# A change to a kernel

A Trainium2 kernel in raw Bass for eight cores. Each change is traced through the code before it is run; then its result is given, and at the end why.

## The inputs

From the reference program:

~~~python
kernel_name = 'mk_seq_preln_d1_jaxref_1024_8058e7'
def setup_inputs(seed: int = 0):
    np.random.seed(seed)
    _w = jnp.asarray
    def _L0_attn_setup():
        import jax, jax.numpy as jnp
        import numpy as np
        import math
        HIDDEN = 1024
        HEADS = 16
        HEAD_DIM = HIDDEN // HEADS
        NUM_FEATURES = 64
        B, N = (4, 4096)
        def _feature_map(x, rf):
            proj = jnp.einsum('bhnd,fd->bhnf', x, rf) / jnp.sqrt(jnp.float32(NUM_FEATURES))
            norm = jnp.linalg.norm(x, axis=-1, keepdims=True)
            return jnp.exp(proj - norm)
        key = jax.random.key(seed)
        ks = jax.random.split(key, 5)
        x = jax.random.normal(ks[0], (B, N, HIDDEN), dtype=jnp.float32)
        w_qkv = jax.random.normal(ks[1], (3 * HIDDEN, HIDDEN), dtype=jnp.float32) / math.sqrt(HIDDEN)
        w_out = jax.random.normal(ks[2], (HIDDEN, HIDDEN), dtype=jnp.float32) / math.sqrt(HIDDEN)
        b_out = jnp.zeros((HIDDEN,), dtype=jnp.float32)
        random_features = jax.random.normal(ks[3], (NUM_FEATURES, HEAD_DIM), dtype=jnp.float32)
        return {'x': x, 'w_qkv': w_qkv, 'w_out': w_out, 'b_out': b_out, 'random_features': random_features}
    _L0_attn_in = _L0_attn_setup()
    def _L0_ffn_setup():
        import jax, jax.numpy as jnp
        import numpy as np
        HIDDEN = 1024
        INTER = 4096
        key = jax.random.key(seed)
        k1, k2, k3, k4, k5 = jax.random.split(key, 5)
        hidden_states = jax.random.normal(k1, (4, 2048, HIDDEN), dtype=jnp.float32)
        W1 = jax.random.normal(k2, (HIDDEN, INTER), dtype=jnp.float32) * (1.0 / np.sqrt(HIDDEN))
        b1 = jax.random.normal(k3, (INTER,), dtype=jnp.float32) * 0.02
        W2 = jax.random.normal(k4, (INTER, HIDDEN), dtype=jnp.float32) * (1.0 / np.sqrt(INTER))
        b2 = jax.random.normal(k5, (HIDDEN,), dtype=jnp.float32) * 0.02
        return {'hidden_states': hidden_states, 'W1': W1, 'b1': b1, 'W2': W2, 'b2': b2}
    _L0_ffn_in = _L0_ffn_setup()
    _d = {
        "L0_attn_x": _L0_attn_in["x"],
        "L0_attn_w_qkv": _L0_attn_in["w_qkv"],
        "L0_attn_w_out": _L0_attn_in["w_out"],
        "L0_attn_b_out": _L0_attn_in["b_out"],
        "L0_attn_random_features": _L0_attn_in["random_features"],
        "L0_ffn_W1": _L0_ffn_in["W1"],
        "L0_ffn_b1": _L0_ffn_in["b1"],
        "L0_ffn_W2": _L0_ffn_in["W2"],
        "L0_ffn_b2": _L0_ffn_in["b2"],
    }
    _x0 = _d["L0_attn_x"]
    _d["L0_attn_x"] = jax.random.normal(jax.random.fold_in(jax.random.key(seed), 1), (8, 2048, 1024), dtype=_x0.dtype)
    del _x0
    return _d
~~~

## The kernel

This version passes the check below. Parts that the changes do not touch are left out, as marked.

~~~python
import math
import numpy as np
from contextlib import ExitStack
import concourse.bass as bass
import concourse.mybir as mybir
from concourse.bass_utils import run_bass_kernel_spmd
F32 = mybir.dt.float32
BF16 = mybir.dt.bfloat16
AF = mybir.ActivationFunctionType
OP = mybir.AluOpType
NCORES = 8
D = 1024
T = 2048
INTER = 4096
NT = T // 128
NC = 4
def build_nc():
    nc = bass.Bass("TRN2", target_bir_lowering=False)
    x_h = nc.dram_tensor("x", [T, D], F32, kind="ExternalInput").ap()
    wq_h = nc.dram_tensor("wq", [2 * 128, 4096], F32, kind="ExternalInput").ap()
    wk_h = nc.dram_tensor("wk", [8 * 128, 1024], F32, kind="ExternalInput").ap()
    wv_h = nc.dram_tensor("wv", [2 * 128, 4096], F32, kind="ExternalInput").ap()
    wo_h = nc.dram_tensor("wo", [2 * 128, 4096], F32, kind="ExternalInput").ap()
    w1_h = nc.dram_tensor("w1", [8 * 128, 4096], F32, kind="ExternalInput").ap()
    w2_h = nc.dram_tensor("w2", [8 * 128, 4096], F32, kind="ExternalInput").ap()
    id_h = nc.dram_tensor("ident", [128, 128], F32, kind="ExternalInput").ap()
    rf2_h = nc.dram_tensor("rf2", [128, 128], F32, kind="ExternalInput").ap()
    obk_h = nc.dram_tensor("obk", [128, 128], F32, kind="ExternalInput").ap()
    nqw_h = nc.dram_tensor("nqw", [128, 64], F32, kind="ExternalInput").ap()
    exp_h = nc.dram_tensor("expf", [128, 1024], F32, kind="ExternalInput").ap()
    bout_h = nc.dram_tensor("bout", [128, 1024], F32, kind="ExternalInput").ap()
    b1_h = nc.dram_tensor("b1", [128, 32], F32, kind="ExternalInput").ap()
    b2_h = nc.dram_tensor("b2", [128, 1024], F32, kind="ExternalInput").ap()
    out_h = nc.dram_tensor("out", [T, D], F32, kind="ExternalOutput").ap()
    es = ExitStack()
    with es:
        def sbuf(n, sh, dt, stack=es):
            return stack.enter_context(nc.sbuf_tensor(n, sh, dt))
        def sem(n):
            return es.enter_context(nc.semaphore(n))
        xr = sbuf("xr", [128, NT * 1024], F32)
        uT = sbuf("uT", [128, NC * 4096], BF16)
        cst = sbuf("cst", [128, 4], F32)
        b1s = sbuf("b1_sb", [128, 32], F32)
        bias = sbuf("bias_rows", [128, 1024], F32)
        ident = sbuf("ident_bf", [128, 128], BF16)
        rf2b = sbuf("rf2_bf", [128, 128], BF16)
        obkb = sbuf("obk_bf", [128, 128], BF16)
        onec = sbuf("onec_bf", [128, 8], BF16)
        nqwb = sbuf("nqw_bf", [128, 64], BF16)
        expfb = sbuf("expf_bf", [128, 1024], BF16)
        ssb = sbuf("s_sb", [128, 8], F32)
        bnst = [sbuf(f"bnst{i}", [128, 12], F32) for i in range(2)]
        mv = sbuf("mv", [128, 2 * 32], F32)
        lnv = sbuf("lnv", [128, 32], F32)
        rstd = sbuf("rstd", [128, 32], F32)
        nkl = sbuf("nkl", [128, 64], F32)
        nk = [sbuf(f"nk{i}", [128, 64], F32) for i in range(NC)]
        ub = [sbuf(f"ub{i}", [128, 1024], BF16) for i in range(2)]
        esq = ExitStack()
        kb2 = sbuf("k2", [128, 4096], BF16, esq)
        kqa = sbuf("ksq_a", [128, 4096], BF16, esq)
        esq.close()
        wqb = sbuf("wq_bf", [128, 8192], BF16)
        esw = ExitStack()
        kb0 = sbuf("k0", [128, 4096], BF16, esw)
        kb1 = sbuf("k1", [128, 4096], BF16, esw)
        esw.close()
        wob = sbuf("wo_bf", [128, 8192], BF16)
        esx = ExitStack()
        wkb = sbuf("wk_bf", [128, 8192], BF16, esx)
        wvb = sbuf("wv_bf", [128, 8192], BF16, esx)
        esx.close()
        esx = ExitStack()
        qp = [sbuf(f"qp{i}", [128, 4096], BF16, esx) for i in range(2)]
        kvb = sbuf("KV_bf", [128, 1024], BF16, esx)
        scols = sbuf("s_cols", [128, 256], BF16, esx)
        rE = sbuf("rE", [128, 512], F32, esx)
        rL = sbuf("rL", [128, 512], F32, esx)
        rRb = sbuf("rRb", [128, 512], BF16, esx)
        ubx = [sbuf(f"ubx{i}", [128, 1024], BF16, esx) for i in range(2)]
        esx.close()
        w2c = [sbuf(f"w2_c{i}", [128, 4096], BF16) for i in range(2)]
        h_odd = sbuf("h_odd", [128, 8192], BF16)
        esy = ExitStack()
        kb3 = sbuf("k3", [128, 4096], BF16, esy)
        kqb = sbuf("ksq_b", [128, 4096], BF16, esy)
        esy.close()
        w2a = [sbuf(f"w2_a{i}", [128, 4096], BF16) for i in range(2)]
        esz = ExitStack()
        kpre = [sbuf(f"kpre{i}", [128, 1024], F32, esz) for i in range(2)]
        kp = [sbuf(f"kp{i}", [128, 1024], BF16, esz) for i in range(2)]
        vb = [sbuf(f"v{i}", [128, 1024], BF16, esz) for i in range(2)]
        esz.close()
        w1a = [sbuf(f"w1_a{i}", [128, 4096], BF16) for i in range(2)]
        ub2 = ub + ubx
# ... lines 97 to 100 left out
        W2s = [w2a, w2c]
        esp = ExitStack()
        Tb = [esp.enter_context(nc.psum_tensor(f"T{i}", [128, 1024], BF16)) for i in range(8)]
        esp.close()
        PP = [es.enter_context(nc.psum_tensor(f"P{i}", [128, 1024], F32)) for i in range(4)]
        def bank(i):
            return PP[i // 2][:, (i % 2) * 512:(i % 2 + 1) * 512]
        TBK = [2 + n % 2 for n in range(16)]
        m_x = [sem(f"x_in{g}") for g in range(NT)]
        m_id, m_rf, m_ob, m_nw, m_ex, m_b1, m_bo, m_b2 = [
            sem(n + "_in") for n in ("ident", "rf", "obk", "nqw", "expf", "b1", "bout", "b2")]
        m_wk = [sem(f"wk_in{i}") for i in range(8)]
        m_wv = [sem(f"wv_in{i}") for i in range(2)]
        m_wq = [sem(f"wq_in{i}") for i in range(2)]
        m_wo = [sem(f"wo_in{i}") for i in range(2)]
        m_w1 = [sem(f"w1_in{i}") for i in range(8)]
        m_w2 = [sem(f"w2_in{i}") for i in range(8)]
        m_tr = [sem(f"tr_in{c}") for c in range(NC)]
        m_out = sem("out_done")
        p_t, p_k, p_nk, p_v, p_p, p_kv, p_ks = [
            sem("pe_" + n) for n in ("tr", "k", "nk", "v", "projk", "kv", "ksum")]
        p_q, p_pj, p_nq, p_den, p_rb, p_m, p_wo, p_h, p_o = [
            sem("pe_" + n) for n in ("q", "projq", "nq", "den", "rb", "m", "wo", "h", "o")]
        a_lnv, a_rs, a_ut, a_k, a_nkl, a_nk, a_kp, a_v, a_kvb, a_q, a_qp, a_rl, a_re, a_rE, a_rn, a_rr, a_m, a_h = [
            sem("act_" + n) for n in ("lnv", "rstd", "uT", "k", "nkl", "nk", "kp", "v", "kvb", "q", "qp", "rl",
                                      "re", "rE", "rn", "rr", "m", "h")]
        a_warm = sem("act_table")
        d_id = sem("dve_ident")
        d_init, d_bn, d_mv, d_u, d_sk, d_kpre, d_ss, d_kz, d_kvb, d_sc, d_sq, d_rD, d_qs, d_m, d_x, d_o = [
            sem("dve_" + n) for n in ("init", "bn", "mv", "u", "sqk", "kpre", "ksum", "kvzero", "kvb", "scols",
                                      "sqq", "rD", "qs", "m", "x", "o")]
        d_b1, d_b2 = sem("dve_bout"), sem("dve_b2")
        N_INIT = 4
        def xt(g):
            return xr[:, g * 1024:(g + 1) * 1024]
        def sp_prog(s):
            def xload(g):
                s.dma_start(out=xt(g), in_=x_h[g * 128:(g + 1) * 128, :]).then_inc(m_x[g], 16)
            for g in range(4):
                xload(g)
            s.wait_ge(m_wk[0], 16)
            for g in range(4, 8):
                xload(g)
            s.wait_ge(m_wk[6], 16)
            for g in range(8, 16):
                xload(g)
            s.wait_ge(d_id, 1)
            s.dma_start(out=bias[:], in_=bout_h).then_inc(m_bo, 16)
            s.dma_start(out=b1s[:], in_=b1_h).then_inc(m_b1, 16)
            s.wait_ge(d_b1, 16)
            s.dma_start(out=bias[:], in_=b2_h).then_inc(m_b2, 16)
            for g in range(NT):
                c = g // 4
                if g % 4 == 0:
                    s.wait_ge(p_q, c * 8 + 8)
                s.wait_ge(d_u, 16 + g + 1)
                s.dma_start(out=uT[:, c * 4096:(c + 1) * 4096].rearrange("p (d t) -> p d t", d=8)
                            [:, :, (g % 4) * 128:(g % 4 + 1) * 128], in_=ub2[g % 4][:],
                            transpose=True).then_inc(m_tr[c], 16)
            for n in range(15):
                s.wait_ge(d_o, 48 + n + 1)
                s.dma_start(out=out_h[n * 128:(n + 1) * 128, :], in_=xt(n)).then_inc(m_out, 16)
            for r in range(2):
                s.wait_ge(d_o, 64 + r)
                s.dma_start(out=out_h[15 * 128:16 * 128, r * 512:(r + 1) * 512],
                            in_=xr[:, 15 * 1024 + r * 512:15 * 1024 + (r + 1) * 512]).then_inc(m_out, 16)
            s.wait_ge(m_out, 17 * 16)
        def pool_prog(g):
            def load(out, in_, s):
                g.dma_start(out=out, in_=in_).then_inc(s, 16)
# ... lines 171 to 179 left out
            load(nqwb[:], nqw_h, m_nw)
            g.wait_ge(p_nk, 3)
            load(wqb[:, 4096:8192], wq_h[128:256, :], m_wq[1])
            g.wait_ge(p_p, 8)
            for i in range(2):
                load(wob[:, i * 4096:(i + 1) * 4096], wo_h[i * 128:(i + 1) * 128, :], m_wo[i])
            g.wait_ge(p_p, 12)
            load(wqb[:, 0:4096], wq_h[0:128, :], m_wq[0])
            def w1(i, dst):
                load(dst, w1_h[i * 128:(i + 1) * 128, :], m_w1[i])
            def w2(i, dst):
                load(dst, w2_h[i * 128:(i + 1) * 128, :], m_w2[i])
            g.wait_ge(p_ks, 16)
            for i in range(2):
                w1(i, W1s[0][i][:])
            g.wait_ge(p_pj, 32)
            g.wait_ge(p_nq, 4)
            for i in range(2):
                w2(i, W2s[0][i][:])
            g.wait_ge(p_wo, 16)
            g.wait_ge(m_tr[3], 64)
            for i in range(2):
                w1(2 + i, W1s[1][i])
                w2(2 + i, W2s[1][i][:])
            for gp in range(2, 4):
                g.wait_ge(p_h, (gp - 1) * 16)
                for i in range(2):
                    w1(2 * gp + i, W1s[gp % 2][i][:] if gp % 2 == 0 else W1s[1][i])
                g.wait_ge(p_o, (gp - 1) * 16)
                for i in range(2):
                    w2(2 * gp + i, W2s[gp % 2][i][:])
        def pe_prog(t):
            free = {}
            def take(*banks):
                for b in banks:
                    for s, v in free.get(b, ()):
                        t.wait_ge(s, v)
            def tr(n):
                b = TBK[n]
                take(b)
                t.wait_ge(d_u, n + 1)
                for dc in range(8):
                    ins = t.transpose(Tb[b][:, dc * 128:(dc + 1) * 128], ub[n % 2][:, dc * 128:(dc + 1) * 128],
                                      ident[:])
                ins.then_inc(p_t, 1)
                free[b] = [(a_ut, n + 1)]
            def kgroup(c, j):
                b = j % 2
                take(b)
                if c == 0:
                    t.wait_ge(m_wk[j], 16)
                if j == 0:
                    t.wait_ge(a_ut, 4 * c + 4)
                for dc in range(8):
                    ins = t.matmul(bank(b), wkb[:, (j * 8 + dc) * 128:(j * 8 + dc + 1) * 128],
                                   uT[:, c * 4096 + dc * 512:c * 4096 + (dc + 1) * 512], start=dc == 0, stop=dc == 7)
                ins.then_inc(p_k, 1)
                free[b] = [(a_k, c * 8 + j + 1)]
            def nkprod(c, b):
                take(b)
                if c == 0:
                    t.wait_ge(m_ob, 16)
                t.wait_ge(d_sk, c * 8 + 8)
                for s4 in range(4):
                    for j in range(8):
                        ins = t.matmul(bank(b)[:, s4 * 16:(s4 + 1) * 16],
                                       kq[c % 2][:, j * 512 + s4 * 128:j * 512 + (s4 + 1) * 128],
                                       obkb[:, 16 * j:16 * (j + 1)], start=j == 0, stop=j == 7)
                ins.then_inc(p_nk, 1)
                free[b] = [(a_nkl, c + 1)]
            def vprod(g):
                c, s4 = g // 4, g % 4
                for r in range(2):
                    b = 4 + r
                    take(b)
                    for dc in range(8):
                        if g == 0 and r == 0 and dc % 4 == 0:
                            t.wait_ge(m_wv[dc // 4], 16)
                        ins = t.matmul(bank(b), uT[:, c * 4096 + dc * 512 + s4 * 128:
                                                   c * 4096 + dc * 512 + (s4 + 1) * 128],
                                       wvb[:, dc * 1024 + r * 512:dc * 1024 + (r + 1) * 512],
                                       start=dc == 0, stop=dc == 7)
                    ins.then_inc(p_v, 1)
                    free[b] = [(a_v, 2 * g + r + 1)]
            def projk(g):
                c, s4 = g // 4, g % 4
                take(2, 3)
                if g == 0:
                    t.wait_ge(m_rf, 16)
                t.wait_ge(a_k, c * 8 + 8)
                for p in range(8):
                    ins = t.matmul(PP[1][:, p * 128:(p + 1) * 128],
                                   kb[c][:, p * 512 + s4 * 128:p * 512 + (s4 + 1) * 128], rf2b[:],
                                   start=True, stop=True)
                ins.then_inc(p_p, 1)
                free[2] = free[3] = [(d_kpre, g + 1)]
            def kvks(g, b):
                t.wait_ge(a_kp, g + 1)
                t.wait_ge(a_v, 2 * g + 2)
                for p in range(8):
                    ins = t.matmul(PP[3][:, p * 128:(p + 1) * 128], vb[g % 2][:, p * 128:(p + 1) * 128],
                                   kp[g % 2][:, p * 128:(p + 1) * 128],
                                   start=g == 0 and p % 4 == 0, stop=g == NT - 1, skip_group_check=True)
                ins.then_inc(p_kv, 1)
                take(b)
                for p in range(8):
                    ins = t.matmul(bank(b)[:, p:p + 1], kp[g % 2][:, p * 128:(p + 1) * 128], onec[:, 0:1],
                                   start=True, stop=True)
                ins.then_inc(p_ks, 1)
                free[b] = [(d_ss, g + 1)]
            def kstage(c):
                for j in range(8):
                    kgroup(c, j)
                    if c >= 1 and j == 1:
                        nkprod(c - 1, 4)
                    if c == 0 and j in (2, 4, 6, 7):
                        tr(4 + (2, 4, 6, 7).index(j))
                    elif 0 < c < 3 and j % 2 == 0:
                        tr(4 * (c + 1) + j // 2)
            def sstage(c):
                for s4 in range(4):
                    g = 4 * c + s4
                    vprod(g)
                    if g == 0:
                        nkprod(3, 0)
                    projk(g)
                    if g > 0:
                        kvks(g - 1, 1)
            def projq(c, p):
                b = 2 + p % 2
                take(b)
                t.wait_ge(a_q, c * 8 + p + 1)
                t.matmul(bank(b), rf2b[:], q_c[:, p * 512:(p + 1) * 512], start=True, stop=True).then_inc(p_pj, 1)
                free[b] = [(a_qp, c * 8 + p + 1)]
            def nqprod(c):
                take(2)
                if c == 0:
                    t.wait_ge(m_nw, 16)
                t.wait_ge(d_sq, c * 8 + 8)
                for a in range(2):
                    for i in range(4):
                        p = 2 * i + a
                        ins = t.matmul(bank(2)[32 * i:32 * (i + 1), :], nqwb[:, 32 * a:32 * (a + 1)],
                                       sqq[:, p * 512:(p + 1) * 512], start=a == 0, stop=a == 1,
                                       tile_position=(0, 32 * i))
                ins.then_inc(p_nq, 1)
                free[2] = [(a_rl, c + 1)]
            def den(c):
                take(3)
                t.wait_ge(a_qp, c * 8 + 8)
                if c == 0:
                    t.wait_ge(d_sc, 4)
                for a in range(2):
                    for i in range(4):
                        p = 2 * i + a
                        ins = t.matmul(bank(3)[32 * i:32 * (i + 1), :], scols[:, 32 * p:32 * (p + 1)],
                                       qp[c % 2][:, p * 512:(p + 1) * 512], start=a == 0, stop=a == 1,
                                       tile_position=(0, 32 * i))
                ins.then_inc(p_den, 1)
                free[3] = [(d_rD, c + 1)]
            def rb(c, p):
                b = 4 + p % 2
                take(b)
                if p == 0:
                    if c == 0:
                        t.wait_ge(m_ex, 16)
                    t.wait_ge(a_rr, c + 1)
                t.matmul(bank(b), expfb[:, p * 128:(p + 1) * 128], rRb[:], start=True, stop=True).then_inc(p_rb, 1)
                free[b] = [(d_qs, c * 8 + p + 1)]
            def mprod(p):
                take(6, 7)
                if p == 0:
                    t.wait_ge(a_kvb, 1)
                    t.wait_ge(d_kvb, 1)
                if p % 4 == 0:
                    t.wait_ge(m_wo[p // 4], 16)
                for r in range(2):
                    ins = t.matmul(bank(6 + r), kvb[:, p * 128:(p + 1) * 128],
                                   wob[:, p * 1024 + r * 512:p * 1024 + (r + 1) * 512], start=True, stop=True)
                ins.then_inc(p_m, 1)
                free[6] = free[7] = [(a_m, p + 1), (d_m, p + 1)]
            def wo(g, lo):
                c, s4 = g // 4, g % 4
                take(lo, lo + 1)
                if s4 == 0:
                    t.wait_ge(d_qs, c * 8 + 8)
                    if c == 0:
                        t.wait_ge(a_m, 8)
                        t.wait_ge(d_m, 8)
                for p in range(8):
                    for r in range(2):
                        ins = t.matmul(bank(lo + r), qp[c % 2][:, p * 512 + s4 * 128:p * 512 + (s4 + 1) * 128],
                                       wob[:, p * 1024 + r * 512:p * 1024 + (r + 1) * 512], start=p == 0, stop=p == 7)
                ins.then_inc(p_wo, 1)
                free[lo] = free[lo + 1] = [(d_x, g + 1)]
            def qstage(c):
                for j in range(8):
                    b = j % 2
                    take(b)
                    if c == 0 and j % 4 == 0:
                        t.wait_ge(m_wq[j // 4], 16)
                    for dc in range(8):
                        ins = t.matmul(bank(b), wqb[:, (j * 8 + dc) * 128:(j * 8 + dc + 1) * 128],
                                       uT[:, c * 4096 + dc * 512:c * 4096 + (dc + 1) * 512],
                                       start=dc == 0, stop=dc == 7)
                    ins.then_inc(p_q, 1)
                    free[b] = [(a_q, c * 8 + j + 1)]
                    if j > 0:
                        projq(c, j - 1)
                    if c == 0:
                        if j == 0:
                            kvks(NT - 1, 4)
                            free[6] = free[7] = [(a_kvb, 1), (d_kvb, 1)]
                        if j >= 3:
                            mprod(j - 3)
                    elif c == 1:
                        if j == 0:
                            den(0)
                        if j < 3:
                            mprod(5 + j)
                        if j >= 4:
                            rb(0, 2 * (j - 4))
                            rb(0, 2 * (j - 4) + 1)
                    else:
                        if 3 <= j <= 6:
                            rb(c - 1, 2 * (j - 3))
                            rb(c - 1, 2 * (j - 3) + 1)
                if c < 2:
                    projq(c, 7)
                    nqprod(c)
            def wostage(c):
                for s4 in range(4):
                    wo(4 * c + s4, 4 + 2 * (s4 % 2))
                    if s4 == 0 and c > 0:
                        projq(c + 1, 7)
                        nqprod(c + 1)
                    if s4 == 1:
                        den(c + 1)
            def ffn1(gp, th, ic):
# ... lines 419 to 426 left out
                for dc in range(8):
                    for r in range(2):
                        ch = 2 * th + r
                        ins = t.matmul(bank(lo + r), w[:, (ic % 4) * 1024 + dc * 128:(ic % 4) * 1024 + (dc + 1) * 128],
                                       uT[:, ch * 4096 + dc * 512:ch * 4096 + (dc + 1) * 512],
                                       start=dc == 0, stop=dc == 7)
                ins.then_inc(p_h, 1)
                free[lo] = free[lo + 1] = [(a_h, (gp * 2 + th) * 8 + ic + 1)]
            def ffn2(gp, th, s8):
# ... lines 436 to 445 left out
                for r, i in order:
# ... lines 447 to 451 left out
                    if last and i == 7:
                        ins.then_inc(p_o, 1)
                if not last:
                    ins.then_inc(p_o, 1)
                free[lo] = free[lo + 1] = [(d_o, blk * 8 + s8 + 1)]
            t.wait_ge(d_id, 1)
            for n in range(4):
                tr(n)
            t.wait_ge(d_init, N_INIT)
            for c in range(NC):
                kstage(c)
# ... lines 463 to 482 left out
        def act_prog(s):
            def ln(n):
                s.wait_ge(d_mv, n + 1)
                s.activation(out=lnv[:, n:n + 1], in_=mv[:, 2 * n + 1:2 * n + 2], func=AF.Ln,
                             bias=cst[:, 0:1]).then_inc(a_lnv, 1)
                s.wait_ge(a_lnv, n + 1)
                s.activation(out=rstd[:, n:n + 1], in_=lnv[:, n:n + 1], func=AF.Exp, scale=-0.5).then_inc(a_rs, 1)
            def ut(n):
                c, s4 = n // 4, n % 4
                s.wait_ge(p_t, n + 1)
                s.copy(out=uT[:, c * 4096:(c + 1) * 4096].rearrange("p (d t) -> p d t", d=8)[:, :, s4 * 128:
                                                                                              (s4 + 1) * 128],
                       in_=Tb[TBK[n]].ap().rearrange("p (d t) -> p d t", d=8)).then_inc(a_ut, 1)
            def kcopy(c, j):
                s.wait_ge(p_k, c * 8 + j + 1)
                s.copy(out=kb[c][:, j * 512:(j + 1) * 512], in_=bank(j % 2)).then_inc(a_k, 1)
            def nkrows(c):
                s.wait_ge(p_nk, c + 1)
                if c > 0:
                    s.wait_ge(a_nk, c)
                s.activation(out=nkl[:], in_=bank(4 if c < 3 else 0)[:, 0:64], func=AF.Ln).then_inc(a_nkl, 1)
                s.wait_ge(a_nkl, c + 1)
                s.activation(out=nk[c][:], in_=nkl[:], func=AF.Exp, scale=0.5).then_inc(a_nk, 1)
            def kstage(c):
                n0 = 4 * (c + 1)
                for j in range(8):
                    if 0 < c < 3 and j == 0:
                        ln(n0 + 1)
                    kcopy(c, j)
                    if c == 0:
                        if j in (0, 2, 4):
                            ln(n0 + j // 2)
                        if j in (2, 4, 6):
                            ut(n0 + j // 2 - 1)
                        if j == 7:
                            ln(n0 + 3)
                            ut(n0 + 3)
                            ln(n0 + 4)
                        continue
                    if j == 1:
                        nkrows(c - 1)
                    if c < 3:
                        if j == 0:
                            ut(n0)
                        elif j == 2:
                            ln(n0 + 2)
                            ut(n0 + 1)
                        elif j == 4:
                            ln(n0 + 3)
                            ut(n0 + 2)
                        elif j == 6:
                            if c < 2:
                                ln(n0 + 4)
                            ut(n0 + 3)
            def sstage(c):
                for s4 in range(4):
                    g = 4 * c + s4
                    for r in range(2):
                        s.wait_ge(p_v, 2 * g + r + 1)
                        if g >= 2:
                            s.wait_ge(p_kv, g - 1)
                        s.copy(out=vb[g % 2][:, r * 512:(r + 1) * 512], in_=bank(4 + r)).then_inc(a_v, 1)
                    if g == 0:
                        nkrows(3)
                    s.wait_ge(d_kpre, g + 1)
                    if g >= 2:
                        s.wait_ge(p_ks, g - 1)
                    s.activation(out=kp[g % 2][:], in_=kpre[g % 2][:], func=AF.Exp).then_inc(a_kp, 1)
            def qcopy(c, j):
                s.wait_ge(p_q, c * 8 + j + 1)
                s.copy(out=q_c[:, j * 512:(j + 1) * 512], in_=bank(j % 2)).then_inc(a_q, 1)
            def qexp(c, p):
                s.wait_ge(p_pj, c * 8 + p + 1)
                s.activation(out=qp[c % 2][:, p * 512:(p + 1) * 512], in_=bank(2 + p % 2), func=AF.Exp,
                             scale=0.125).then_inc(a_qp, 1)
            def mcopy(p):
                s.wait_ge(p_m, p + 1)
                s.copy(out=wob[:, p * 1024:p * 1024 + 512], in_=bank(6)).then_inc(a_m, 1)
            def rows(c):
                s.wait_ge(p_nq, c + 1)
                if c > 0:
                    s.wait_ge(a_rn, c)
                s.activation(out=rE[:], in_=bank(2), func=AF.Ln).then_inc(a_rl, 1)
                s.wait_ge(a_rl, c + 1)
                s.activation(out=rL[:], in_=rE[:], func=AF.Exp, scale=0.5).then_inc(a_re, 1)
                s.wait_ge(a_re, c + 1)
                s.activation(out=rE[:], in_=rL[:], func=AF.Exp, bias=cst[:, 1:2]).then_inc(a_rE, 1)
            def recip(c):
                s.wait_ge(d_rD, c + 1)
                s.activation(out=rL[:], in_=rE[:], func=AF.Ln).then_inc(a_rn, 1)
                s.wait_ge(a_rn, c + 1)
                if c > 0:
                    s.wait_ge(p_rb, 8 * c)
                s.activation(out=rRb[:], in_=rL[:], func=AF.Exp, scale=-1.0).then_inc(a_rr, 1)
            def qstage(c):
                for j in range(8):
                    qcopy(c, j)
                    if c == 0 and j == 0:
                        s.wait_ge(p_kv, NT)
                        s.wait_ge(d_kz, 2)
                        s.copy(out=kvb[0:64, :].rearrange("p (a f) -> p a f", a=8)[:, :, 0:64],
                               in_=PP[3][0:64, :].rearrange("p (a f) -> p a f", a=8)[:, :, 0:64]).then_inc(a_kvb, 1)
                    if c == 1 and j == 0:
                        rows(0)
                    if c >= 2 and j == 0:
                        ln(16 + 4 * (c - 2) + 3)
                    if j > 0:
                        qexp(c, j - 1)
                    if c == 0 and j >= 3:
                        mcopy(j - 3)
                    if c == 1 and j < 3:
                        mcopy(5 + j)
                    if c == 1 and j == 1:
                        recip(0)
                if c < 2:
                    qexp(c, 7)
            def wostage(c):
                n0 = 16 + 4 * c
                if c > 0:
                    qexp(c + 1, 7)
                rows(c + 1)
                ln(n0)
                ln(n0 + 1)
                recip(c + 1)
                ln(n0 + 2)
            def hidden(gp, th, ic):
                blk = 2 * gp + th
                s.wait_ge(p_h, blk * 8 + ic + 1)
                if blk >= 2 and ic == 0:
                    s.wait_ge(p_o, (blk - 1) * 8)
                i = 8 * gp + ic
                s.activation(out=h[blk % 2][:, ic * 1024:(ic + 1) * 1024], in_=PP[(ic + 1) % 2][:], func=AF.Relu,
                             bias=b1s[:, i:i + 1]).then_inc(a_h, 1)
            s.dma_start(out=bias[:, 0:128], in_=id_h).then_inc(m_id, 16)
            s.wait_ge(d_init, N_INIT)
            s.activation(out=lnv[:, 31:32], in_=cst[:, 0:1], func=AF.Ln).then_inc(a_warm, 1)
            ln(0)
# ... lines 620 to 652 left out
        def dve_prog(v):
            def stats(n):
                x = xt(n % 16)
                if n < 16:
                    v.wait_ge(m_x[n], 16)
                else:
                    v.wait_ge(d_x, n - 16 + 1)
                if n >= 2:
                    v.wait_ge(d_mv, n - 1)
                for r in range(2):
                    v.bn_stats(bnst[n % 2][:, 6 * r:6 * (r + 1)], x[:, r * 512:(r + 1) * 512]).then_inc(d_bn, 1)
                v.wait_ge(d_bn, 2 * n + 2)
                v.bn_aggr(mv[:, 2 * n:2 * n + 2], bnst[n % 2].ap().rearrange("p (a b) -> p a b", a=2)
                          ).then_inc(d_mv, 1)
            def norm(n):
                v.wait_ge(a_rs, n + 1)
                if n >= 20:
                    if n % 4 == 0:
                        v.wait_ge(m_tr[(n - 20) // 4], 64)
                elif 2 <= n < 18:
                    v.wait_ge(p_t, n - 1)
                u = ub[n % 2] if n < 16 else ub2[n % 4]
                v.tensor_scalar(out=u[:], in0=xt(n % 16), scalar1=mv[:, 2 * n:2 * n + 1],
                                scalar2=rstd[:, n:n + 1], op0=OP.subtract, op1=OP.mult).then_inc(d_u, 1)
            def sqk(c, j):
                v.wait_ge(a_k, c * 8 + j + 1)
                src = kb[c][:, j * 512:(j + 1) * 512]
                v.tensor_mul(kq[c % 2][:, j * 512:(j + 1) * 512], src, src).then_inc(d_sk, 1)
            def ksum(g, b):
                v.wait_ge(p_ks, g + 1)
                if g > 0:
                    v.wait_ge(d_ss, g)
                v.tensor_add(ssb[:], ssb[:], bank(b)[:, 0:8]).then_inc(d_ss, 1)
            def kstage(c):
                n0 = 4 * (c + 1)
                for j in range(8):
                    if c == 0:
                        sqk(0, j)
                        if j in (0, 2, 4, 6):
                            stats(n0 + j // 2)
                            norm(n0 + j // 2)
                        if j == 7:
                            stats(n0 + 4)
                            norm(n0 + 4)
                    else:
                        if c < 3 and j in (0, 2, 4):
                            stats(n0 + j // 2 + 1)
                        if c < 2 and j == 6:
                            stats(n0 + 4)
                        sqk(c, j)
                        if c < 3 and j in (0, 2, 4):
                            norm(n0 + j // 2 + 1)
                        if c < 2 and j == 6:
                            norm(n0 + 4)
            def sstage(c):
                for s4 in range(4):
                    g = 4 * c + s4
                    v.wait_ge(p_p, g + 1)
                    v.wait_ge(a_nk, c + 1)
                    if g >= 2:
                        v.wait_ge(a_kp, g - 1)
                    v.scalar_tensor_tensor(
                        out=kpre[g % 2].ap().rearrange("p (a f) -> p a f", a=16),
                        in0=PP[1].ap().rearrange("p (a f) -> p a f", a=16), scalar=0.125,
                        in1=nk[c][:, s4 * 16:(s4 + 1) * 16][:, :, None].broadcast_to([128, 16, 64]),
                        op0=OP.mult, op1=OP.subtract).then_inc(d_kpre, 1)
                    if g > 0:
                        ksum(g - 1, 1)
                    if g == 0:
                        v.wait_ge(m_bo, 16)
                    v.tensor_add(xt(g), xt(g), bias[:]).then_inc(d_b1, 1)
            def sqq_(c, j):
                v.wait_ge(a_q, c * 8 + j + 1)
                src = q_c[:, j * 512:(j + 1) * 512]
                v.tensor_mul(sqq[:, j * 512:(j + 1) * 512], src, src).then_inc(d_sq, 1)
            def mcopy(p):
                v.wait_ge(p_m, p + 1)
                v.tensor_copy(wob[:, p * 1024 + 512:(p + 1) * 1024], bank(7)).then_inc(d_m, 1)
            def denom(c):
                v.wait_ge(p_den, c + 1)
                v.wait_ge(a_rE, c + 1)
                v.tensor_add(rE[:], rE[:], bank(3)).then_inc(d_rD, 1)
            def qscale(c, p):
                v.wait_ge(p_rb, c * 8 + p + 1)
                f = qp[c % 2][:, p * 512:(p + 1) * 512]
                v.tensor_mul(f, bank(4 + p % 2), f).then_inc(d_qs, 1)
            def resid(g, lo):
                v.wait_ge(p_wo, g + 1)
                v.wait_ge(d_b1, g + 1)
                v.tensor_add(xt(g), xt(g), PP[lo // 2][:]).then_inc(d_x, 1)
            def qstage(c):
                if c == 0:
                    v.wait_ge(p_v, 2 * NT)
                    v.memset(kvb[:], 0.0).then_inc(d_kz, 1)
                    v.memset(scols[:], 0.0).then_inc(d_kz, 1)
                for j in range(8):
                    sqq_(c, j)
                    if c == 0:
                        if j == 0:
                            v.wait_ge(p_kv, NT)
                            v.wait_ge(d_kz, 2)
                            v.tensor_copy(kvb[64:128, :].rearrange("p (a f) -> p a f", a=8)[:, :, 64:128],
                                          PP[3][64:128, :].rearrange("p (a f) -> p a f", a=8)[:, :, 64:128]
                                          ).then_inc(d_kvb, 1)
                            ksum(NT - 1, 4)
                            v.wait_ge(d_ss, NT)
                            sc_v = scols.ap().rearrange("p (i a r h) -> p i a r h", i=4, a=2, r=8)
                            for a in range(2):
                                for u in range(2):
                                    lo = 64 * u
                                    src = ssb[lo:lo + 64, :].rearrange("p (i a) -> p i a", a=2)[:, :, a:a + 1]
                                    v.tensor_copy(sc_v[lo:lo + 64, :, a, :, 2 * a + u],
                                                  src.broadcast_to([64, 4, 8])).then_inc(d_sc, 1)
                        if j >= 3:
                            mcopy(j - 3)
                    elif c == 1:
                        if j == 0:
                            denom(0)
                        if j < 3:
                            mcopy(5 + j)
                        if j >= 4:
                            qscale(0, 2 * (j - 4))
                            qscale(0, 2 * (j - 4) + 1)
                    else:
                        if j < 2:
                            norm(16 + 4 * (c - 2) + 2 + j)
                        if 3 <= j <= 6:
                            qscale(c - 1, 2 * (j - 3))
                            qscale(c - 1, 2 * (j - 3) + 1)
# ... lines 782 to 794 left out
            def accum(blk, s8):
                g = (blk % 2) * 8 + s8
                lo = 6 if s8 % 2 == 0 else 4
                if blk < 2:
                    v.wait_ge(d_x, g + 1)
                elif blk < 4:
                    v.wait_ge(d_b2, g + 1)
                else:
                    v.wait_ge(d_o, (blk - 2) * 8 + s8 + 1)
                if blk == 7 and s8 == 7:
                    for r in range(2):
                        v.wait_ge(p_o, blk * 8 + s8 + 1 + r)
                        x = xr[:, g * 1024 + r * 512:g * 1024 + (r + 1) * 512]
                        v.tensor_add(x, x, bank(lo + r)).then_inc(d_o, 1)
                else:
                    v.wait_ge(p_o, blk * 8 + s8 + 1)
                    v.tensor_add(xt(g), xt(g), PP[lo // 2][:]).then_inc(d_o, 1)
            v.memset(cst[:, 0:1], 1e-5).then_inc(d_init, 1)
            v.memset(cst[:, 1:2], math.log(1e-6)).then_inc(d_init, 1)
            v.memset(onec[:], 1.0).then_inc(d_init, 1)
            v.memset(ssb[:], 0.0).then_inc(d_init, 1)
            stats(0)
            v.wait_ge(m_id, 16)
            v.tensor_copy(ident[:], bias[:, 0:128]).then_inc(d_id, 1)
            stats(1)
            norm(0)
            stats(2)
            norm(1)
            stats(3)
            norm(2)
            norm(3)
            v.wait_ge(d_init, N_INIT)
            for c in range(NC):
                kstage(c)
# ... lines 829 to 850 left out
            for blk in range(8):
                if blk == 2:
                    v.wait_ge(m_b2, 16)
                    for g in range(NT):
                        v.wait_ge(d_o, g + 1)
                        v.tensor_add(xt(g), xt(g), bias[:]).then_inc(d_b2, 1)
                for s8 in range(8):
# ... lines 858 to 876 left out
    def blocks(w):
        return np.ascontiguousarray(w.reshape(8, 128, 8, 128).transpose(3, 0, 2, 1).reshape(128, 8192))
# ... lines 879 to 903 left out
    def pieces(w, n):
        return np.ascontiguousarray(w.reshape(128, n, -1).transpose(1, 0, 2).reshape(n * 128, -1))
# ... lines 906 to 920 left out
~~~

## The check

Each version is built for the chip and then run in the instruction-level simulator with its race detector on. The run must end, and the outputs must be finite and agree with the reference within bounds. A version can fail by a data race, a semaphore race, a deadlock, NaN or inf, wrong values, a read of memory that it has not written, or a refusal by the build. The simulator fills memory that was never written with NaN and refuses most reads of bytes that still belong to an earlier tile.

## Change 1, to the kernel above

~~~diff
--- before.py
+++ after.py
@@ -46,10 +46,9 @@
         ident = sbuf("ident_bf", [128, 128], BF16)
         rf2b = sbuf("rf2_bf", [128, 128], BF16)
         obkb = sbuf("obk_bf", [128, 128], BF16)
-        onec = sbuf("onec_bf", [128, 8], BF16)
+        onec = sbuf("onec", [128, 8], F32)
         nqwb = sbuf("nqw_bf", [128, 64], BF16)
         expfb = sbuf("expf_bf", [128, 1024], BF16)
-        ssb = sbuf("s_sb", [128, 8], F32)
         bnst = [sbuf(f"bnst{i}", [128, 12], F32) for i in range(2)]
         mv = sbuf("mv", [128, 2 * 32], F32)
         lnv = sbuf("lnv", [128, 32], F32)
@@ -79,6 +78,9 @@
         rL = sbuf("rL", [128, 512], F32, esx)
         rRb = sbuf("rRb", [128, 512], BF16, esx)
         ubx = [sbuf(f"ubx{i}", [128, 1024], BF16, esx) for i in range(2)]
+        esx.close()
+        esx = ExitStack()
+        kacc = sbuf("k_acc", [128, 1024], F32, esx)
         esx.close()
         w2c = [sbuf(f"w2_c{i}", [128, 4096], BF16) for i in range(2)]
         h_odd = sbuf("h_odd", [128, 8192], BF16)
@@ -126,11 +128,11 @@
                                       "re", "rE", "rn", "rr", "m", "h")]
         a_warm = sem("act_table")
         d_id = sem("dve_ident")
-        d_init, d_bn, d_mv, d_u, d_sk, d_kpre, d_ss, d_kz, d_kvb, d_sc, d_sq, d_rD, d_qs, d_m, d_x, d_o = [
-            sem("dve_" + n) for n in ("init", "bn", "mv", "u", "sqk", "kpre", "ksum", "kvzero", "kvb", "scols",
+        d_init, d_bn, d_mv, d_u, d_sk, d_kpre, d_acc, d_kz, d_kvb, d_sc, d_sq, d_rD, d_qs, d_m, d_x, d_o = [
+            sem("dve_" + n) for n in ("init", "bn", "mv", "u", "sqk", "kpre", "kacc", "kvzero", "kvb", "scols",
                                       "sqq", "rD", "qs", "m", "x", "o")]
         d_b1, d_b2 = sem("dve_bout"), sem("dve_b2")
-        N_INIT = 4
+        N_INIT = 3
         def xt(g):
             return xr[:, g * 1024:(g + 1) * 1024]
         def sp_prog(s):
@@ -189,7 +191,8 @@
                 load(dst, w1_h[i * 128:(i + 1) * 128, :], m_w1[i])
             def w2(i, dst):
                 load(dst, w2_h[i * 128:(i + 1) * 128, :], m_w2[i])
-            g.wait_ge(p_ks, 16)
+            g.wait_ge(p_kv, 16)
+            g.wait_ge(d_acc, 16)
             for i in range(2):
                 w1(i, W1s[0][i][:])
             g.wait_ge(p_pj, 32)
@@ -273,7 +276,7 @@
                                    start=True, stop=True)
                 ins.then_inc(p_p, 1)
                 free[2] = free[3] = [(d_kpre, g + 1)]
-            def kvks(g, b):
+            def kvsum(g):
                 t.wait_ge(a_kp, g + 1)
                 t.wait_ge(a_v, 2 * g + 2)
                 for p in range(8):
@@ -281,12 +284,14 @@
                                    kp[g % 2][:, p * 128:(p + 1) * 128],
                                    start=g == 0 and p % 4 == 0, stop=g == NT - 1, skip_group_check=True)
                 ins.then_inc(p_kv, 1)
-                take(b)
+            def ksprod():
+                take(4)
+                t.wait_ge(d_acc, NT)
                 for p in range(8):
-                    ins = t.matmul(bank(b)[:, p:p + 1], kp[g % 2][:, p * 128:(p + 1) * 128], onec[:, 0:1],
+                    ins = t.matmul(bank(4)[:, p:p + 1], kacc[:, p * 128:(p + 1) * 128], onec[:, 0:1],
                                    start=True, stop=True)
                 ins.then_inc(p_ks, 1)
-                free[b] = [(d_ss, g + 1)]
+                free[4] = [(d_sc, 4)]
             def kstage(c):
                 for j in range(8):
                     kgroup(c, j)
@@ -304,7 +309,7 @@
                         nkprod(3, 0)
                     projk(g)
                     if g > 0:
-                        kvks(g - 1, 1)
+                        kvsum(g - 1)
             def projq(c, p):
                 b = 2 + p % 2
                 take(b)
@@ -384,11 +389,13 @@
                                        start=dc == 0, stop=dc == 7)
                     ins.then_inc(p_q, 1)
                     free[b] = [(a_q, c * 8 + j + 1)]
+                    if c == 0 and j == 1:
+                        ksprod()
                     if j > 0:
                         projq(c, j - 1)
                     if c == 0:
                         if j == 0:
-                            kvks(NT - 1, 4)
+                            kvsum(NT - 1)
                             free[6] = free[7] = [(a_kvb, 1), (d_kvb, 1)]
                         if j >= 3:
                             mprod(j - 3)
@@ -546,7 +553,8 @@
                         nkrows(3)
                     s.wait_ge(d_kpre, g + 1)
                     if g >= 2:
-                        s.wait_ge(p_ks, g - 1)
+                        s.wait_ge(p_kv, g - 1)
+                        s.wait_ge(d_acc, g - 1)
                     s.activation(out=kp[g % 2][:], in_=kpre[g % 2][:], func=AF.Exp).then_inc(a_kp, 1)
             def qcopy(c, j):
                 s.wait_ge(p_q, c * 8 + j + 1)
@@ -678,11 +686,13 @@
                 v.wait_ge(a_k, c * 8 + j + 1)
                 src = kb[c][:, j * 512:(j + 1) * 512]
                 v.tensor_mul(kq[c % 2][:, j * 512:(j + 1) * 512], src, src).then_inc(d_sk, 1)
-            def ksum(g, b):
-                v.wait_ge(p_ks, g + 1)
-                if g > 0:
-                    v.wait_ge(d_ss, g)
-                v.tensor_add(ssb[:], ssb[:], bank(b)[:, 0:8]).then_inc(d_ss, 1)
+            def featsum(g):
+                v.wait_ge(a_kp, g + 1)
+                if g == 0:
+                    v.tensor_copy(kacc[:], kp[0][:]).then_inc(d_acc, 1)
+                else:
+                    v.wait_ge(d_acc, g)
+                    v.tensor_add(kacc[:], kacc[:], kp[g % 2][:]).then_inc(d_acc, 1)
             def kstage(c):
                 n0 = 4 * (c + 1)
                 for j in range(8):
@@ -716,11 +726,11 @@
                         in0=PP[1].ap().rearrange("p (a f) -> p a f", a=16), scalar=0.125,
                         in1=nk[c][:, s4 * 16:(s4 + 1) * 16][:, :, None].broadcast_to([128, 16, 64]),
                         op0=OP.mult, op1=OP.subtract).then_inc(d_kpre, 1)
-                    if g > 0:
-                        ksum(g - 1, 1)
                     if g == 0:
                         v.wait_ge(m_bo, 16)
                     v.tensor_add(xt(g), xt(g), bias[:]).then_inc(d_b1, 1)
+                    if g > 0:
+                        featsum(g - 1)
             def sqq_(c, j):
                 v.wait_ge(a_q, c * 8 + j + 1)
                 src = q_c[:, j * 512:(j + 1) * 512]
@@ -742,6 +752,7 @@
                 v.tensor_add(xt(g), xt(g), PP[lo // 2][:]).then_inc(d_x, 1)
             def qstage(c):
                 if c == 0:
+                    featsum(NT - 1)
                     v.wait_ge(p_v, 2 * NT)
                     v.memset(kvb[:], 0.0).then_inc(d_kz, 1)
                     v.memset(scols[:], 0.0).then_inc(d_kz, 1)
@@ -754,13 +765,13 @@
                             v.tensor_copy(kvb[64:128, :].rearrange("p (a f) -> p a f", a=8)[:, :, 64:128],
                                           PP[3][64:128, :].rearrange("p (a f) -> p a f", a=8)[:, :, 64:128]
                                           ).then_inc(d_kvb, 1)
-                            ksum(NT - 1, 4)
-                            v.wait_ge(d_ss, NT)
+                        if j == 1:
+                            v.wait_ge(p_ks, 1)
                             sc_v = scols.ap().rearrange("p (i a r h) -> p i a r h", i=4, a=2, r=8)
                             for a in range(2):
                                 for u in range(2):
                                     lo = 64 * u
-                                    src = ssb[lo:lo + 64, :].rearrange("p (i a) -> p i a", a=2)[:, :, a:a + 1]
+                                    src = bank(4)[lo:lo + 64, 0:8].rearrange("p (i a) -> p i a", a=2)[:, :, a:a + 1]
                                     v.tensor_copy(sc_v[lo:lo + 64, :, a, :, 2 * a + u],
                                                   src.broadcast_to([64, 4, 8])).then_inc(d_sc, 1)
                         if j >= 3:
@@ -812,7 +823,6 @@
             v.memset(cst[:, 0:1], 1e-5).then_inc(d_init, 1)
             v.memset(cst[:, 1:2], math.log(1e-6)).then_inc(d_init, 1)
             v.memset(onec[:], 1.0).then_inc(d_init, 1)
-            v.memset(ssb[:], 0.0).then_inc(d_init, 1)
             stats(0)
             v.wait_ge(m_id, 16)
             v.tensor_copy(ident[:], bias[:, 0:128]).then_inc(d_id, 1)
~~~

### Trace

1. The hunks in order.
   - `onec` goes from BF16 [128,8] (16 B) to F32 (32 B). `ssb` (32 B) goes away.
   - `kacc`, F32 [128,1024], 4096 B, is added in a third `esx` scope at the base of `wkb`, `qp[0]` and `w2c[0]`.
   - `d_ss` becomes `d_acc`; `N_INIT` goes 4 to 3.
   - Pool: the first w1 load waits `p_kv` 16 and `d_acc` 16 in place of `p_ks` 16.
   - PE: `kvks` is split into `kvsum(g)` (bank pair 6/7) and one `ksprod()` (bank 4, `p_ks`, `free[4]`), called at `c == 0 and j == 1`.
   - ACT: the kp exp waits `p_kv` g-1 and `d_acc` g-1.
   - DVE: `ksum` becomes `featsum`, called in `sstage` after the bias add and once at the head of `qstage(0)`; the scols copies move to j == 1 and read bank 4; the ssb memset goes.

2. Space. Before: xr 65536 + uT 32768 + cst 16 + b1s 128 + bias 4096 + ident/rf2b/obkb 768 + onec 16 + nqwb 128 + expfb 2048 + ssb 32 + bnst 96 + mv 256 + lnv 128 + rstd 128 + nkl 256 + nk 1024 + ub 4096 = 111520. Then wqb, wob, w2c, h_odd, w2a and w1a at 16384 each give 209824, of about 208 KiB usable. The change takes off 16 B if nothing is padded, and `kacc` lies inside the closed region. It fits.

3. Does the 16 B shift matter for alignment? If the allocator packs bytes, `ub` moves from 107424 (a multiple of 32) to 107408 (not one). `ub2[g % 4]` is the source of the transposing DMA, and the Trainium skill's DMA page lists 32-byte SBUF alignment for that transpose. The destination `uT` starts at 98304, before every changed name, and keeps its place. If each tensor is padded to 32 B, nothing is misaligned. The printed lines do not show which holds, nor whether the rule reaches the source. This remains a residual risk, not a finding.

4. `kacc` against `wkb`. First write: `v.tensor_copy(kacc[:], kp[0][:])` in featsum(0), DVE iteration g=1. Last reader of `wkb`: kgroup(3,7). Before that point DVE ran `sqk(3,7)`, which has `v.wait_ge(a_k, c * 8 + j + 1)` = 32; ACT raises a_k to 32 only after `p_k` 32, which sits on the last kgroup matmul. The write is ordered after all `wkb` reads.

5. `kacc` against `qp[0]`. The 4096 B cover qp[0] columns 0 to 2047, that is p = 0..3. ACT's qexp(0,0) writes there after `s.wait_ge(p_pj, c * 8 + p + 1)` = 1. On PE, `ksprod()` stands before `projq(c, j - 1)` at j=1, so the kacc reads precede the matmul that raises p_pj to 1. The Trainium skill's TensorE page says matmuls start and complete in program order, so p_pj 1 implies the reads are done. DVE's last write of kacc is ordered by PE's `t.wait_ge(d_acc, NT)`. `w2c[0]` is filled only after p_wo 16, much later.

6. The kacc chain on DVE. featsum(0) makes d_acc 1; featsum(g) waits `d_acc` ≥ g, then adds and makes g+1; featsum(15) waits 15 and makes 16. The same-engine read after write has its wait each time. The first write is a copy, so no uninitialised bytes enter. Columns 0..1023 are all written.

7. kp reuse. `kp[g % 2]` is rewritten by exp(g). Its old readers are kvsum(g-2), giving p_kv g-1, and featsum(g-2), giving d_acc g-1. ACT waits both for g ≥ 2. For g=2 both values are 1. The removed `p_ks` wait is replaced by these two.

8. Can these waits lock?
   - At g=2, DVE runs iteration 1 (kpre(1), add, featsum(0) after a_kp 1, which gives d_acc 1), then kpre(2).
   - ACT exp(2) needs d_kpre 3, p_kv 1 and d_acc 1; PE iteration 1 ends with kvsum(0), needing a_kp 1 and a_v 2.
   - At g=8, exp(8) needs d_acc 7 from DVE iteration 7, which needs a_kp 7, that is exp(6).
   - At the end, featsum(15) needs a_kp 16; exp(15) needs d_kpre 16, p_kv 14 and d_acc 14, all raised in iteration 14 or earlier save kpre(15), which precedes featsum(14).
   
   No cycle appears.

9. The qstage(0) head. PE j=0: q group, kvsum(15) with a_kp 16 and a_v 32. ACT j=0 copies kvb after p_kv 16 and d_kz 2; DVE has raised d_kz after featsum(15) and p_v 32, neither needing qstage work. PE j=1: q group, ksprod with d_acc 16. DVE j=1: `sqq_(0,1)` waits a_q 2, from ACT's qcopy(0,1), which waits p_q 2. DVE then waits `p_ks` 1. PE's later work does not stand before any of these. It closes.

10. Bank 4. ksprod runs `take(4)`. vprod's left-out part aside, its printed tail sets `free[b] = [(a_v, 2 * g + r + 1)]`, so the last value is a_v 31. Then DVE reads bank 4 after p_ks 1, on the last of eight matmuls. `free[4] = [(d_sc, 4)]` makes rb(0,0) wait for all four copies. Between, projq uses banks 2/3, mprod 6/7 and the q groups 0/1. The removed use of bank 1 leaves its last entry at a_k 32 from kgroup(3,7). No bank collision is found.

11. Operand legality of ksprod. Both operands are F32: kacc columns as the stationary 128×128, onec column 0 as a one-column moving operand; the output is F32 PSUM. Bank columns 0..7 each get a single `start=True, stop=True` matmul; clearing has_written bits leaves the data of earlier columns, as the Trainium skill's PSUM page says. Mixing F32 with BF16 does not occur inside one matmul, which is why `onec` changed dtype. `onec` has no other printed user.

12. DVE operands. `tensor_add(kacc, kacc, kp)` has F32 out with one BF16 input, both starting at partition 0. The scols copies read bank(4)[lo:lo+64, 0:8], one PSUM input, into SBUF. scols was zeroed with d_kz 2 awaited at j=0 before j=1 overwrites it.

13. Meaning. bank(4)[m, p] = Σ over partitions of kacc[·, p·128+m], where kacc already sums the 16 token tiles. That equals the former ssb column p, with F32 sums. den's visible use `t.wait_ge(d_sc, 4)` stays and comes in qstage(1).

14. Pool. The w1 loads into w1a cover kpre, kp and vb. kvsum(15) waited a_kp 16, so p_kv 16 covers kpre reads by ACT and the kp and vb reads by PE; d_acc 16 covers DVE's kp reads. In printed code nothing else touches these bytes afterward.

15. N_INIT. Three memsets increment `d_init` to 3; all printed waits use the name. PE's wait of 3 orders the onec memset. Unprinted lines could mention a removed name; that is not guessed at.

16. Weighing: the riskiest new access is kacc sharing bytes with `qp[0]`, closed by `ksprod()` ahead of `projq(c, j - 1)` on in-order PE and by qexp's `p_pj` wait. The one open doubt is the possible 16 B shift of the transpose sources. No certain fault was met, so the forecast is a pass.

Verdict before the run: it passes the check (chance of passing: 82 in 100).

### Result

The version passed the check. It also gave the right result on a Trainium2 chip.

## Why change 1 passed

A near version failed with a data race:

~~~text
RaceCondition: Single-core race (core 0)
WRITE(qp0) without proper synchronization with prior op READ(k_acc) which is PE instruction #1042, but this WRITE is only synchronized with PE instructions through #1041.
Prior Instruction I-1290 :  PE Matmult out=[dt.float32@P2_set:[[1024, 128], [1, 1]]] in=[dt.float32@onec_set:[[8, 128], [1, 1]], dt.float32@k_acc_set:[[1024, 128], [1, 128]]] start_tensor_calc=True stop_tensor_calc=True tile_size=(128, 128) tile_position=(0, 0) 
Current Instruction I-4869 : ACT Activation out=[dt.bfloat16@qp0_set:[[4096, 128], [1, 512]]] in=[dt.float32@P1_set:[[1024, 128], [1, 512]], 0, 0.125, 0] func=ActivationFunctionType.Exp  update:S[act_qp]++1
~~~

From that version to this one:

~~~diff
--- before.py
+++ after.py
@@ -390,4 +390,6 @@
                     ins.then_inc(p_q, 1)
                     free[b] = [(a_q, c * 8 + j + 1)]
+                    if c == 0 and j == 1:
+                        ksprod()
                     if j > 0:
                         projq(c, j - 1)
@@ -396,6 +398,4 @@
                             kvsum(NT - 1)
                             free[6] = free[7] = [(a_kvb, 1), (d_kvb, 1)]
-                        if j == 1:
-                            ksprod()
                         if j >= 3:
                             mprod(j - 3)
~~~

The place most easily broken is `kacc`, whose bytes overlap `qp[0]`. ACT's `qexp(0,0)` writes `qp[0]` columns 0 to 511, which is 1024 B over `kacc` columns 0 to 255, and it waits only `s.wait_ge(p_pj, c * 8 + p + 1)` = 1. That count is put on the matmul of `projq(0,0)`, issued at j=1. In this version `ksprod()` stands directly before `projq(c, j - 1)`, so all eight reads of `kacc` precede the matmul that raises `p_pj` to 1. TensorE matmuls complete in program order, which the Trainium skill's TensorE page states, so the wait covers them.

The near version called `ksprod()` after `projq(0,0)`. Its message names exactly that pair: PE Matmult I-1290 reads `k_acc` with `onec`, ACT Activation I-4869 (Exp, scale 0.125, `update:S[act_qp]++1`) writes `qp0`. The write is synchronized with PE through #1041, while the read is #1042: consistent with `projq(0,0)` being the last matmul before the first `ksprod` matmul. The deciding rule is from the code: a wait covers only what precedes the increment it names.

The passing version also ran correctly on the chip.

The trace in hindsight. The forecast was right. Step 5 decided it: it places `ksprod()` before `projq(c, j - 1)` and ties `qexp(0,0)` to `p_pj` 1, the very order whose reversal raced. Two steps hold false words, and neither changes a conclusion. Step 3 says that `uT` starts at 98304; by the sizes in step 2 it starts at 65536, after `xr`, and ends at 98304, and as both are multiples of 32 the point stands. Step 10 speaks of a left-out part of `vprod`, which is printed whole; its value a_v 31 is right. Step 3's doubt about a possible 16 B shift of the transpose sources is settled by the chip result: whether or not there was such a shift, no harm came of it here. Step 15 left unseen uses of removed names open, and the build settles that.

To carry over. When a new buffer is laid over a region that a later stage rewrites, find the semaphore the rewriter waits on and check that every read of the new buffer comes before the instruction that raises that count, on an engine that completes in order.
